# A change to a kernel

A Trainium2 kernel in raw Bass. Each change is traced through the code before it is run; then its result is given, and at the end why.

## The inputs

From the reference program:

~~~python
kernel_name = 'mk_flamingo_gated_d2_seqx_r8_09ebe9'
~~~

The reference program's inputs, by name, type and shape:

~~~text
x: float32 [2, 512, 128]
ctx_1024: float32 [2, 77, 128]
mask_Bx1xSxS2_ik1: int32 [2, 1, 512, 77]
g_xattn: float32 [2]
g_ffn: float32 [2]
L0_xattn_Wq: float32 [128, 128]
L0_xattn_bq: float32 [128]
L0_xattn_Wk: float32 [128, 128]
L0_xattn_bk: float32 [128]
L0_xattn_Wv: float32 [128, 128]
L0_xattn_bv: float32 [128]
L0_xattn_Wo: float32 [128, 128]
L0_xattn_bo: float32 [128]
L0_ffn_router_w: float32 [128, 8]
L0_ffn_w1: float32 [8, 128, 512]
L0_ffn_b1: float32 [8, 512]
L0_ffn_w2: float32 [8, 512, 128]
L0_ffn_b2: float32 [8, 128]
L0_ffn_sw1: float32 [128, 512]
L0_ffn_sb1: float32 [512]
L0_ffn_sw2: float32 [512, 128]
L0_ffn_sb2: float32 [128]
L1_xattn_Wv: float32 [128, 128]
L1_xattn_Wk: float32 [128, 128]
L1_xattn_Wq: float32 [128, 128]
L1_xattn_Wo: float32 [128, 128]
L1_xattn_bo: float32 [128]
L1_ffn_router_prob: float32 [4, 256, 4]
L1_ffn_norm_w: float32 [128]
L1_ffn_norm_b: float32 [128]
L1_ffn_q_w: float32 [128, 128]
L1_ffn_q_b: float32 [128]
L1_ffn_k_w: float32 [128, 128]
L1_ffn_k_b: float32 [128]
L1_ffn_v_w: float32 [128, 128]
L1_ffn_v_b: float32 [128]
L1_ffn_o_w: float32 [128, 128]
L1_ffn_o_b: float32 [128]
~~~

## The kernel

This version passes the check below. Parts that the changes do not touch are left out, as marked.

~~~python
from contextlib import ExitStack
import numpy as np
import concourse.bass as bass
from concourse import mybir
F32 = mybir.dt.float32
BF16 = mybir.dt.bfloat16
I32 = mybir.dt.int32
U32 = mybir.dt.uint32
ALU = mybir.AluOpType
ACT = mybir.ActivationFunctionType
AX = mybir.AxisListType
P = 128
B = 2
S = 512
D = 128
NT = B * S // P
TB = S // P
H = 16
DH = D // H
NK = 77
E = 8
F = 512
FC = F // P
CAP = 320
SLOTS = E * CAP
ST = SLOTS // P
NTOK = B * S
ROW = D + 1
H2 = 8
DH2 = D // H2
EPS = 1e-5
SHARED_SCALE = 0.1
BIG = float(2.0 ** 100)
NONE = 4096.0
FEPS = float(np.finfo(np.float32).eps)
QROW = NK
MROW = QROW + 6 * DH
MROW2 = 6 * DH2
QPART = (0, 0, 0, 1, 1, 2)
KPART = (0, 1, 2, 0, 1, 0)
HEADS_OF_WEIGHT = {"L0_xattn_Wq": H, "L0_xattn_Wk": H, "L1_xattn_Wq": H, "L1_xattn_Wk": H, "L1_ffn_q_w": 8, "L1_ffn_k_w": 8}
HEADS_OF = [H2 >> e for e in range(TB)]
NQ = [P * sum(h < n for n in HEADS_OF) for h in range(H2)]
PACKS = [[(0, 0), (1, 512), (4, 896)], [(2, 0), (3, 256), (5, 512), (6, 640), (7, 768)]]
PACK_W = [1024, 896]
PACK_AT = [0, 1024]
# ... lines 47 to 49 left out
O_AT = [[(0, 0)], [(1, 0), (4, 3 * P)], [(2, 0), (5, 2 * P), (6, 3 * P)], [(3, 0), (7, 2 * P)]]
WEIGHTS = ["L0_xattn_Wq", "L0_xattn_Wk", "L0_xattn_Wv", "L0_xattn_Wo",
           "L1_xattn_Wq", "L1_xattn_Wk", "L1_xattn_Wv", "L1_xattn_Wo",
           "L1_ffn_q_w", "L1_ffn_k_w", "L1_ffn_v_w", "L1_ffn_o_w"]
QK_ROWS = [("L0_xattn_bq", "L0_xattn_bk"), ("L1_ffn_q_b", "L1_ffn_k_b")]
ROWS = [("L0_ffn_b1", E * FC), ("L0_ffn_sb1", FC), ("L1_ffn_norm_w", 1), ("L1_ffn_norm_b", 1)]
ROW_AT = {"L0_xattn_bq": 0, "L0_xattn_bk": 1}
# ... lines 57 to 60 left out
NROWS = _n - 2
ROW_AT["L1_ffn_q_b"], ROW_AT["L1_ffn_k_b"] = _n, _n + 1
NCOLS = _n + 2
BC = ["L0_xattn_bv", "L0_xattn_bo", "L0_ffn_sb2", "L1_xattn_bo", "L1_ffn_v_b", "L1_ffn_o_b"]
BC_AT = {name: i for i, name in enumerate(BC)}
def work_jobs():
    jobs = []
    def add(who, *names):
        jobs.extend((name, who) for name in names)
    def cross_attention(L):
        add("dve", ("nT", L, 0))
        if L == "A":
            add("act", ("weights", 1), ("weights", 2), ("columns",))
        add("dve", ("pv", L, 0, 0), ("nT", L, 1))
        if L == "A":
            add("dve", ("kv", "C"))
        add("dve", *[("pv", L, 0, g) for g in range(1, 4)])
        add("dve", ("pv", L, 1, 0), ("onT", L, 0), ("pv", L, 1, 1), ("y", L, 0), ("pv", L, 1, 2), ("pv", L, 1, 3))
        add("act", ("xT", "B" if L == "A" else "D", 0), ("onT", L, 1))
# ... lines 80 to 99 left out
JOBS = work_jobs()
JOB = {name: n for n, (name, _) in enumerate(JOBS)}
def taken(n):
    who = JOBS[n][1]
    return who, sum(1 for _, w in JOBS[:n + 1] if w == who)
LN = {(L, b): 2 * i + b for i, L in enumerate("ABCD") for b in range(B)}
XI = {("A", 0): 0, ("A", 1): 1, ("C", 0): 2, ("C", 1): 3, ("D", 0): 4, ("D", 1): 5}
O_N = {(L, b, k): 4 * i + 2 * b + k + 1 for i, L in enumerate("AC") for b in range(B) for k in range(2)}
QM_UNITS = {"A": 16, "C": 16, "D": len(QM2)}
T_UNITS = 8
LEAD = 4
T_AFTER = {"A": (9, 11, 13, 15), "C": (9, 11, 13, 15), "D": (8, 10, 12, 14)}
def qm_index(L, b, u):
    before = {"A": 0, "C": 32, "D": 64}[L]
    return before + b * QM_UNITS[L] + u
def t_index(L, b, u):
    return ({"A": 0, "C": 2, "D": 4}[L] + b) * T_UNITS + u
def build(nc, a, out):
    with ExitStack() as ctx:
        def sb(name, shape, dt=F32):
            return ctx.enter_context(nc.sbuf_tensor(name, shape, dt))
        def sem(name):
            return ctx.enter_context(nc.semaphore(name))
        def dram(name, shape, dt):
            return nc.dram_tensor(name, shape, dt, kind="Internal").ap()
        qm = ctx.enter_context(nc.psum_tensor("qm", [P, 2, 512], F32))
        ts = ctx.enter_context(nc.psum_tensor("ts", [P, 4, 512], F32))
        wk = ctx.enter_context(nc.psum_tensor("wk", [P, 2, 512], F32))
# ... lines 128 to 143 left out
        mnegT = sb("mnegT", [NK, NTOK], BF16)
# ... lines 145 to 179 left out
        qst = sb("qst", [P, B, H, S], BF16)
# ... lines 181 to 234 left out
        dve = sem("dve_chain")
        pol = sem("pool_chain")
        mneg_ready, some_ready = sem("mneg_ready"), sem("some_ready")
        setup_mm, setup_ev = sem("setup_mm"), sem("setup_ev")
        tg_ready, tgs_ready, bias_ready = sem("tg_ready"), sem("tgs_ready"), sem("bias_ready")
        kv_mm, kparts_ready, vst_ready = sem("kv_mm"), sem("kparts_ready"), sem("vst_ready")
        kst_in = [sem(f"kst_in{i}") for i in range(2)]
        mask_rows_in = [sem(f"mask_rows_in{b}") for b in range(B)]
        var_ready, rstd_ready, xn_ready, xb_ready = sem("var_ready"), sem("rstd_ready"), sem("xn_ready"), sem("xb_ready")
        job_mm, job_dve, job_act = sem("job_mm"), sem("job_dve"), sem("job_act")
        qparts_ready, k2parts_ready, kpad = sem("qparts_ready"), sem("k2parts_ready"), sem("kpad")
        qst_in = [sem(f"qst_in{i}") for i in range(6)]
        k2st_in = [sem(f"k2st_in{i}") for i in range(2)]
        nst_in = [sem(f"nst_in{i}") for i in range(6)]
# ... lines 249 to 263 left out
        def done(*name):
            who, value = taken(JOB[name])
            return (job_dve if who == "dve" else job_act), value
        norm_w, norm_b = (col[:, ROW_AT[n]:ROW_AT[n] + 1] for n in ("L1_ffn_norm_w", "L1_ffn_norm_b"))
        EV_WEIGHTS, EV_SOME0, EV_CONTEXT, EV_MASK, EV_SOME1 = range(1, 6)
        def q_bank(L, b, u):
            n = qm_index(L, b, u)
            if b == 1 and u > T_AFTER[L][0] - 2:
                return qm[:, n % 2, :], 2
            return (qm if n % 4 < 2 else ts)[:, n % 4, :], 4
        def o_banks(b, k):
            return ts[:, 0:2, :] if b == 1 and k == 1 else qm[:, 0:2, :]
        def q_parts(L, b):
            return parts[1 if L != "D" and b == 1 else 0]
        C_IDENT, C_HALF, C_IDENTB, C_ONES, C_KST, C_KID, C_KST1, C_TRI, C_VST, C_IOTA, C_SIDX, C_KST2 = range(2, 14)
        x_dram = a["x"].rearrange("b (t p) d -> p b t d", p=P)
        out_dram = out.rearrange("b (t p) d -> p b t d", p=P)
        block = ctx.enter_context(nc.Block())
        @block.sync
        def _(sp):
            def bcast(name):
                return a[name].partition_broadcast(P)
            def row(name):
                src = a[name]
                src = src.rearrange("e (c p) -> (e c) p", p=D) if len(src.shape) == 2 else src.rearrange("(c p) -> c p", p=D)
                at = ROW_AT[name] - 2
                return rows[at:at + dict(ROWS)[name], :], src
            def weights(g):
                for i in range(4 * g, 4 * g + 4):
                    sp.dma_start(wn[:, i, :], a[WEIGHTS[i]]).then_inc(w_in[g], 16)
            def k_ones(L):
                for b in range(B):
                    sp.dma_start(kst[MROW:MROW + 3, L, :, b, 0:NK], onesb[0:3, 0:NK].unsqueeze(1).broadcast_to([3, H, NK])).then_inc(kst_in[L], 16)
            def mask_rows(b):
                c = slice(S * b, S * b + S)
                sp.dma_start(qst[0:NK, b, :, :], mnegT[:, c].unsqueeze(1).broadcast_to([NK, H, S])).then_inc(mask_rows_in[b], 16)
            def k_stack(L):
                sp.wait_ge(kparts_ready, L + 1)
                for j, part in enumerate(KPART):
                    sp.dma_start(kst[QROW + DH * j:QROW + DH * j + DH, L, :, :, :].rearrange("p h b k -> p h (b k)"),
                                 kparts[L][:, part, :, :].rearrange("p b k -> p (b k)")).then_inc(kst_in[L], 16)
            def q_stack(L, b):
                i = XI[L, b]
                dh, nh, row0 = (DH2, H2, 0) if L == "D" else (DH, H, QROW)
                for part in range(3):
                    sp.wait_ge(qparts_ready, 3 * i + part + 1)
                    for j in (j for j in range(6) if QPART[j] == part):
                        sp.dma_start(qst[row0 + dh * j:row0 + dh * j + dh, b, 0:nh, :], q_parts(L, b)[:, part, :]).then_inc(qst_in[i], 16)
            def k2_stack(b):
                for part in range(3):
                    sp.wait_ge(k2parts_ready, 3 * b + part + 1)
                    for j in (j for j in range(6) if KPART[j] == part):
                        sp.dma_start(kst2[DH2 * j:DH2 * j + DH2, b, :, :], parts[1][:, part, :]).then_inc(k2st_in[b], 16)
            def max_rows(L, b):
                i = XI[L, b]
                nh = H2 if L == "D" else H
                row = MROW2 if L == "D" else MROW
                sp.wait_ge(*done("nT", L, b))
                sp.dma_start(qst[row:row + 3, b, 0:nh, :], nsT[0:3 * nh, :]).then_inc(nst_in[i], 16)
            sp.dma_start(x[:, 0:TB, :], x_dram[:, 0]).then_inc(x_in[0], 16)
            sp.dma_start(mask_i[:, :, :], a["mask_Bx1xSxS2_ik1"].rearrange("b o (t p) k -> p (b o t) k", p=P)).then_inc(mask_in, 16)
            weights(0)
            sp.dma_start(ctx_sb[:, :, :], a["ctx_1024"].rearrange("b k d -> k b d")).then_inc(ctx_in, 16)
            for j, name in enumerate(QK_ROWS[0]):
                sp.dma_start(qk_rows[j:j + 1, 0, :], a[name].rearrange("(c p) -> c p", p=D)).then_inc(rows_in, 16)
            sp.dma_start(x[:, TB:NT, :], x_dram[:, 1]).then_inc(x_in[1], 16)
            for i, name in enumerate(BC[:2]):
                sp.dma_start(bc[:, BC_AT[name], :], bcast(name)).then_inc(bc_in, 16)
            sp.wait_ge(const, C_KST)
            k_ones(0)
            k_stack(0)
            sp.wait_ge(setup_ev, EV_MASK)
            mask_rows(0)
            q_stack("A", 0)
            mask_rows(1)
            q_stack("A", 1)
            sp.dma_start(gates_in[:, 0:2], bcast("g_xattn")).then_inc(gate_in, 16)
            sp.dma_start(gates_in[:, 2:4], bcast("g_ffn")).then_inc(gate_in, 16)
            weights(1)
            weights(2)
            for j, name in enumerate(QK_ROWS[1]):
                sp.dma_start(qk_rows[j:j + 1, 1, :], a[name].rearrange("(c p) -> c p", p=D)).then_inc(rows3_in, 16)
            for name, _ in ROWS:
                sp.dma_start(*row(name)).then_inc(rows2_in, 16)
            max_rows("A", 0)
            for name in BC[2:]:
                sp.dma_start(bc[:, BC_AT[name], :], bcast(name)).then_inc(bc2_in, 16)
            sp.wait_ge(const, C_KST1)
            k_ones(1)
            sp.dma_start(rw[:, :], a["L0_ffn_router_w"]).then_inc(moe_in[0], 16)
            sp.dma_start(sw1[:, :], a["L0_ffn_sw1"]).then_inc(moe_in[0], 16)
            sp.dma_start(sw2[:, :, :], a["L0_ffn_sw2"].rearrange("(c p) h -> p c h", p=P)).then_inc(moe_in[0], 16)
            max_rows("A", 1)
            k_stack(1)
            for e in range(E):
                sp.dma_start(w1[:, e, :], a["L0_ffn_w1"][e]).then_inc(moe_in[1], 16)
                sp.dma_start(w2[:, e, :, :], a["L0_ffn_w2"][e].rearrange("(c p) h -> p c h", p=P)).then_inc(moe_in[2], 16)
            sp.dma_start(b2[:, :, :], bcast("L0_ffn_b2")).then_inc(moe_in[2], 16)
            sp.wait_ge(fill_src, 1)
            sp.dma_start(xs_d.rearrange("(i p) r -> p i r", p=P), fill[:, :].unsqueeze(1).broadcast_to([P, ST, ROW])).then_inc(fill_xs, 16)
            sp.dma_start(y_d.rearrange("(c t p) d -> p (c t) d", p=P, t=NT), fill[:, 0:D].unsqueeze(1).broadcast_to([P, 2 * NT, D])).then_inc(fill_y, 16)
            sp.wait_ge(scat, 16 * 2 * NT)
            xs_v = xs_d.rearrange("(i p) r -> p i r", p=P)
# ... lines 367 to 371 left out
            for b in range(B):
                for c in range(2):
                    t = slice(TB * b, TB * b + TB)
                    sp.dma_start(y12[:, c, t, :], y_v[:, c, t, :]).then_inc(y_in[b], 16)
            for b in range(B):
# ... lines 377 to 389 left out
        def _(pool):
            n_own = [0]
            def own(ins):
                n_own[0] += 1
                ins.then_inc(pol, 1)
                pool.wait_ge(pol, n_own[0])
            pool.memset(ident[:, :], 0.0).then_inc(const, 1)
            pool.wait_ge(const, 1)
            pool.affine_select(out=ident[:, :], in_=ident[:, :], compare_op=ALU.not_equal, fill=1.0, base=0,
                               pattern=[[-1, P]], channel_multiplier=1).then_inc(const, 1)
            pool.memset(half[:, :], -0.5).then_inc(const, 1)
            pool.wait_ge(const, C_IDENT)
            pool.tensor_copy(identb[:, :], ident[:, :]).then_inc(const, 1)
            pool.memset(onesb[:, :], 1.0).then_inc(const, 1)
            def pow_rstd(L, b):
                n = 2 if L == "D" else 1
                pool.wait_ge(var_ready, LN[L, b] + 1)
                pool.tensor_tensor(rstd[:, b, 0:n, :], ve[:, b, 0:n, :],
                                   half[:, 0:n * TB].rearrange("p (n t) -> p n t", n=n), ALU.pow).then_inc(rstd_ready, 1)
            pool.wait_ge(const, C_HALF)
            pow_rstd("A", 0)
            pool.memset(kst[:, 0, :, :, :].rearrange("p h b k -> p (h b k)").bitcast(U32), 0).then_inc(const, 1)
            pow_rstd("A", 1)
            pool.wait_ge(const, C_KST)
            kid = kst[0:NK, 0, :, :, 0:NK].rearrange("p h b k -> p (h b) k")
            pool.affine_select(out=kid, in_=kid, compare_op=ALU.not_equal, fill=BIG, base=0,
                               pattern=[[0, H * B], [-1, NK]], channel_multiplier=1).then_inc(const, 1)
            pool.memset(kst[:, 1, :, :, :].rearrange("p h b k -> p (h b k)").bitcast(U32), 0).then_inc(const, 1)
            pool.affine_select(out=trib[:, :], in_=onesb[:, :], compare_op=ALU.is_gt, fill=0.0, base=0,
                               pattern=[[1, P]], channel_multiplier=-1).then_inc(const, 1)
            for L in range(2):
                own(pool.memset(vst[L][:, :, :, :], 0.0))
            for L in range(2):
                m = pool.memset(vst[L][0:NK, :, :, DH:DH + 1], 1.0)
                if L == 0:
                    own(m)
            m.then_inc(const, 1)
            pool.memset(fill[:, 0:D], 0.0)
            pool.memset(fill[:, D:ROW], NONE).then_inc(fill_src, 1)
            own(pool.iota(iota8i[:, :, :], pattern=[[0, NT], [1, E]], base=-E, channel_multiplier=0))
            own(pool.tensor_copy(iota8[:, :, :], iota8i[:, :, :]))
            own(pool.iota(toki[:, :], pattern=[[P, NT]], base=0, channel_multiplier=1))
            pool.tensor_copy(xn[:, :, D], toki[:, :]).then_inc(const, 1)
            own(pool.iota(sidx_i[:, :], pattern=[[0, ST // 5], [P, 5]], base=0, channel_multiplier=1))
            own(pool.tensor_copy(sidx[:, :], sidx_i[:, :]))
            own(pool.tensor_scalar(sidx_t[:, :], sidx[:, :], float(CAP), float(-CAP), ALU.is_ge, ALU.mult))
            pool.tensor_tensor(sidx[:, :], sidx[:, :], sidx_t[:, :], ALU.add).then_inc(const, 1)
            def x_bias(L, b, row, x_ready, value):
                pool.wait_ge(x_ready, value)
                t = slice(TB * b, TB * b + TB)
                pool.tensor_tensor(xb[:, t, :], x[:, t, :], bc[:, row, :].unsqueeze(1).broadcast_to([P, TB, D]),
                                   ALU.add).then_inc(xb_ready, 1)
            pool.wait_ge(rows3_in, 32)
# ... lines 443 to 498 left out
        def _(pe):
            def wait_bank(n):
                if n >= 2:
                    who, value = taken(n - 2)
                    pe.wait_ge(job_dve if who == "dve" else job_act, value)
                return wk[:, n % 2, :]
            def transposes_x(L, b):
                w = wait_bank(JOB["xT", L, b])
                for t in range(TB):
                    pe.wait_ge(xn_ready, TB * LN[L, b] + t + 1)
                    m = pe.transpose(w[:, P * t:P * t + P], xn[:, TB * b + t, 0:D], ident[:, :])
                m.then_inc(job_mm, 1)
            def x_cols(b, t=None):
                return xT[:, S * b:S * b + S] if t is None else xT[:, S * b + P * t:S * b + P * t + P]
            def wait_taken(name):
                pe.wait_ge(*done(*name))
            def project_q(L, b):
                w = wait_bank(JOB["q", L, b])
                wait_taken(("xT", L, b))
                pe.matmul(w, wT[:, 0 if L == "A" else 4, :], x_cols(b), start=True, stop=True).then_inc(job_mm, 1)
            def project_d(b, name):
                w = wait_bank(JOB[name, "D", b])
                wait_taken(("xT", "D", b))
                if name == "v":
                    for t in range(TB):
                        m = pe.matmul(w[:, P * t:P * t + P], x_cols(b, t), wT[:, 10, :], start=True, stop=True)
                else:
                    m = pe.matmul(w, wT[:, 8 if name == "q" else 9, :], x_cols(b), start=True, stop=True)
                m.then_inc(job_mm, 1)
            def scores_q(L, b, u):
# ... lines 529 to 532 left out
                if u == 0:
                    pe.wait_ge(qst_in[XI[L, b]], 96)
                    if L == "A":
                        pe.wait_ge(mask_rows_in[b], 16)
                        pe.wait_ge(kst_in[0], 16 * 8)
                        pe.wait_ge(const, C_KID)
# ... lines 539 to 554 left out
            def transposes_max(L, b):
                nh = 3 * (H2 if L == "D" else H)
                w = wait_bank(JOB["nT", L, b])
                pe.wait_ge(nsp_ready, XI[L, b] + 1)
                wb = w.bitcast(BF16)
                src = nsp[:, :, :, :].rearrange("p t s h -> p (t s h)")
                for t in range(TB):
                    m = pe.transpose(wb[0:nh, P * t:P * t + P], src[:, nh * t:nh * t + nh], identb[:, :])
                m.then_inc(job_mm, 1)
            def scores_t(L, b, u):
                n = t_index(L, b, u)
                if u == 0:
                    pe.wait_ge(nst_in[XI[L, b]], 16)
                if b == 0 and u < 2:
                    pe.wait_ge(qm_max, qm_index(L, 1, T_AFTER[L][0] - 2) + 1)
# ... lines 570 to 583 left out
            def values(L, b, g):
                w = wait_bank(JOB["pv", L, b, g])
                if b == 0 and g == 0:
                    pe.wait_ge(vst_ready, 2)
                pe.wait_ge(t_exp, t_index(L, b, 2 * g + 1) + 1)
                for j in range(4):
                    h = 4 * g + j
                    m = pe.matmul(w[32 * j:32 * j + 32, :], vst[0 if L == "A" else 1][:, b, h, :], pr[:, h, :],
                                  start=True, stop=True)
                m.then_inc(job_mm, 1)
            def values_d(b, kt):
                bank = wk[:, JOB["pv", "D", 0] % 2, :] if b == 0 else qm[:, 0, :]
                if kt == 0:
                    if b == 0:
                        wait_bank(JOB["pv", "D", 0])
                    wait_taken(("v", "D", b))
                pe.wait_ge(t_exp, t_index("D", b, 2 * kt + 1) + 1)
# ... lines 601 to 611 left out
            def token_major(L, b, k):
                wait_taken(("pv", L, b, 2 * k + 1))
                if (b, k) in ((0, 1), (1, 0)):
                    pe.wait_ge(o_taken, O_N[L, b, k] - 1)
                for i in range(2):
                    for t in range(TB):
                        m = pe.transpose(o_banks(b, k)[:, i, P * t:P * t + P], oT[:, 2 * k + i, P * t:P * t + P], ident[:, :])
                m.then_inc(o_mm, 1)
            def channel_major(L, b):
                w = wait_bank(JOB["onT", L, b])
                pe.wait_ge(o_taken, O_N[L, b, 1])
                for t in range(TB):
                    m = pe.transpose(w[:, P * t:P * t + P], on[:, t, :], ident[:, :])
                m.then_inc(job_mm, 1)
            def project_out(L, b):
                w = wait_bank(JOB["y", L, b])
                wait_taken(("onT", L, b))
                for t in range(TB):
                    m = pe.matmul(w[:, P * t:P * t + P], onT[:, P * t:P * t + P], wT[:, 3 if L == "A" else 7, :],
                                  start=True, stop=True)
                m.then_inc(job_mm, 1)
            def token_major_d(b):
                w = wait_bank(JOB["oT", "D", b, 0])
                if b == 0:
                    wait_taken(("pv", "D", 0))
                else:
                    pe.wait_ge(pv1_taken, 1)
                for t in range(TB):
                    n = P if t < TB - 1 else 96
                    m = pe.transpose(w[:, P * t:P * t + n], oT[0:n, 0, P * t:P * t + P], ident[0:n, 0:n])
                m.then_inc(job_mm, 1)
            def channel_major_d(b):
                w = wait_bank(JOB["onT", "D", b])
                wait_taken(("oT", "D", b, 0))
                for e in range(TB):
                    n = D >> e
                    m = pe.transpose(w[0:n, P * e:P * e + P], on[:, e, 0:n], ident[:, :])
                m.then_inc(job_mm, 1)
            def project_out_d(b):
                w = wait_bank(JOB["y", "D", b])
                wait_taken(("onT", "D", b))
                for e in range(TB):
                    n = D >> e
                    m = pe.matmul(w[:, P * e:P * e + n], onT[0:n, P * e:P * e + P], wT[0:n, 11, 0:n], start=True, stop=True)
                m.then_inc(job_mm, 1)
            def later_weights():
                for g in (1, 2):
                    w = wait_bank(JOB["weights", g])
                    pe.wait_ge(w_in[g], 64)
                    for i in range(4):
                        m = pe.transpose(w[:, P * i:P * i + P], wn[:, 4 * g + i, :], ident[:, :])
                    m.then_inc(job_mm, 1)
                w = wait_bank(JOB["columns",])
                pe.wait_ge(rows2_in, 16 * len(ROWS))
                pe.wait_ge(perm_ready[1], 1)
                pe.transpose(w[:, 2:2 + NROWS], rows[:, :], ident[0:NROWS, 0:NROWS])
                pe.transpose(w[:, 2 + NROWS:NCOLS], qk_perm[:, 1, :], ident[0:2, 0:2]).then_inc(job_mm, 1)
            def logits(b):
                w = wait_bank(JOB["logits", b])
                wait_taken(("xT", "B", b))
                if b == 0:
                    pe.wait_ge(moe_in[0], 48)
                for t in range(TB):
                    m = pe.matmul(w[:, E * t:E * t + E], x_cols(b, t), rw[:, :], start=True, stop=True)
                m.then_inc(job_mm, 1)
            def positions(c):
                w = wait_bank(JOB["pos", c])
                pe.wait_ge(hot_ready, c + 1)
                chosen = hotb[:, c, :, :].rearrange("p t e -> p (t e)")
                wv = w[:, 0:NT * E].rearrange("p (t e) -> p t e", t=NT)
                pe.matmul(w[:, 0:NT * E], trib[:, :], chosen, start=True, stop=False, skip_group_check=True)
                for t in range(NT - 1):
                    m = pe.matmul(wv[:, t + 1:, :], onesb[:, :], hotb[:, c, t, :].unsqueeze(1).broadcast_to([P, NT - 1 - t, E]),
                                  start=False, stop=(c == 1 and t == NT - 2), skip_group_check=True)
                if c == 0:
                    m = pe.matmul(w[:, NT * E:2 * NT * E], onesb[:, :], chosen, start=False, stop=True, skip_group_check=True)
                m.then_inc(job_mm, 1)
            def key_product(k_out, layer):
                return pe.matmul(k_out, wT[:, 4 * layer + 1, :], ctxT[:, :], start=True, stop=True)
            def value_products(v_out, layer):
                for b in range(B):
                    m = pe.matmul(v_out[:, P * b:P * b + P], ctxT[:, NK * b:NK * b + NK], wT[:, 4 * layer + 2, :],
                                  start=True, stop=True)
                return m
            def some_rows(b, bank):
                pe.wait_ge(some_ready, 1)
                for t in range(TB):
                    tt = TB * b + t
                    m = pe.matmul(bank[:, P * t:P * t + P], some_b[:, tt:tt + 1].broadcast_to([P, P]), identb[:, :], start=True, stop=True)
                m.then_inc(setup_mm, 1)
            def keys_and_values_c():
                w = wait_bank(JOB["kv", "C"])
                wait_taken(("weights", 1))
                key_product(w[:, 0:B * NK], 1)
                value_products(w[0:NK, 2 * P:4 * P], 1).then_inc(job_mm, 1)
            def scores_and_maxima(L):
                for u in range(QM_UNITS[L]):
# ... lines 709 to 749 left out
            pe.wait_ge(const, C_IDENT)
            pe.wait_ge(w_in[0], 64)
            for i in range(4):
                m = pe.transpose(ts[:, 0, P * i:P * i + P], wn[:, i, :], ident[:, :])
            m.then_inc(setup_mm, 1)
            pe.wait_ge(const, C_IDENTB)
            some_rows(0, qm[:, 1, :])
            pe.wait_ge(perm_ready[0], 1)
            pe.wait_ge(ctx_in, 16)
            pe.transpose(ts[:, 1, 0:2], qk_perm[:, 0, :], ident[0:2, 0:2])
            for b in range(B):
                m = pe.transpose(ts[:, 1, P + NK * b:P + NK * b + NK], ctx_sb[:, b, :], ident[0:NK, 0:NK])
            m.then_inc(setup_mm, 1)
            transposes_x("A", 0)
            pe.wait_ge(setup_ev, EV_CONTEXT)
            key_product(ts[:, 2, 0:B * NK], 0).then_inc(kv_mm, 1)
            project_q("A", 0)
            pe.wait_ge(mneg_ready, 1)
            for t in range(NT):
                m = pe.transpose(qm[:, 0, :].bitcast(BF16)[0:NK, P * t:P * t + P], mneg[:, t, :], identb[:, :])
            m.then_inc(setup_mm, 1)
            transposes_x("A", 1)
            some_rows(1, ts[:, 3, :])
            project_q("A", 1)
            value_products(ts[0:NK, 2, 2 * P:4 * P], 0).then_inc(kv_mm, 1)
            pe.wait_ge(setup_ev, EV_SOME1)
            pe.wait_ge(vst_ready, 2)
            pe.wait_ge(kparts_ready, 1)
            cross_attention("A")
            project_out("A", 1)
            logits(0)
            transposes_x("B", 1)
            logits(1)
            def hidden(n, lhs, rhs, width):
                if n >= 4:
                    pe.wait_ge(hid_act, n - 3)
                elif n == 0:
                    pe.wait_ge(t_exp, t_index("A", 1, T_UNITS - 1) + 1)
                pe.matmul(ts[:, n % 4, 0:width], lhs, rhs, start=True, stop=True).then_inc(hid_mm, 1)
            for c in range(FC):
                for b in range(B):
                    hidden(2 * c + b, sw1[:, P * c:P * c + P], x_cols(b), S)
                if c < 2:
                    positions(c)
            for b in range(B):
                pe.wait_ge(hid_act, 2 * FC)
# ... lines 796 to 802 left out
            for n in range(ST // 4):
                w = wait_bank(JOB["xg", n])
                pe.wait_ge(xg_in[n], 16)
                for j in range(4):
                    m = pe.transpose(w[:, P * j:P * j + P], xg[:, 4 * n + j, 0:D], ident[:, :])
                m.then_inc(job_mm, 1)
            def expert_hidden(e):
                if e == 0:
                    pe.wait_ge(moe_in[1], 16 * E)
                who, value = taken(JOB["xg", (CAP * (e + 1) - 1) // 512])
                pe.wait_ge(job_act, value)
                for c in range(FC):
                    hidden(2 * FC + FC * e + c, w1[:, e, P * c:P * c + P], xgT[:, CAP * e:CAP * e + CAP], CAP)
            def expert_out(i):
                n = 2 + i
                pe.wait_ge(out_ev, n - 1)
                k, r = 2 * (i // 5), i % 5
                pieces = {0: [(k, 0, P, 0)], 1: [(k, P, P, 0)], 2: [(k, 2 * P, 64, 0), (k + 1, 0, 64, 64)],
                          3: [(k + 1, 64, P, 0)], 4: [(k + 1, 64 + P, P, 0)]}[r]
                for e, s0, m_, p0 in pieces:
                    pe.wait_ge(hid_act, 2 * FC + FC * e + FC)
                    for c in range(FC):
                        m = pe.matmul(qm[p0:p0 + m_, n % 2, 0:D], he[:, e % 3, c, s0:s0 + m_], w2[:, e, c, :],
                                      start=(c == 0), stop=(c == FC - 1))
                m.then_inc(out_mm, 1)
# ... lines 828 to 874 left out
        def _(act):
            def job(name):
                n = JOB[name]
                act.wait_ge(job_mm, n + 1)
                return wk[:, n % 2, :]
            def take_weights(g, w):
                nh = HEADS_OF_WEIGHT[WEIGHTS[4 * g]]
                act.activation(wT[:, 4 * g:4 * g + 2, :].rearrange("p i (d h) -> p i h d", h=nh),
                               w[:, 0:2 * P].rearrange("p (i h d) -> p i h d", i=2, h=nh), ACT.Copy)
                return act.activation(wT[:, 4 * g + 2:4 * g + 4, :].rearrange("p i d -> p (i d)"), w[:, 2 * P:4 * P], ACT.Copy)
            def take_xT(L, b):
                w = job(("xT", L, b))
                dst = xT[:, S * b:S * b + S]
                if L == "D":
                    act.wait_ge(xT_zero, b + 1)
                    for t in range(TB):
                        n = D >> t
                        m = act.activation(dst[0:n, P * t:P * t + P], w[0:n, P * t:P * t + P], ACT.Identity,
                                           scale=norm_w[0:n], bias=norm_b[0:n])
                    m.then_inc(job_act, 1)
                else:
                    act.activation(dst, w, ACT.Copy).then_inc(job_act, 1)
            def take_onT(L, b):
                act.activation(onT[:, :], job(("onT", L, b)), ACT.Copy).then_inc(job_act, 1)
            def take_qk(L, b, name):
                w = job((name, L, b))
                if name == "q":
# ... lines 902 to 906 left out
                    else:
                        act.wait_ge(qst_in[XI[{("C", 0): ("A", 0), ("D", 0): ("C", 0), ("D", 1): ("D", 0)}[L, b]]], 96)
                else:
                    dst, high, ready, before = kf2, parts[1][:, 0, :], k2parts_ready, 3 * b
                    scale, bias = float(D) ** -0.5, bk2[:, 0:1]
                    if b == 0:
                        act.wait_ge(bk2_ready, 1)
                    act.wait_ge(qst_in[XI["C", 1]] if b == 0 else k2st_in[0], 96)
                if before > 0:
                    act.wait_ge(ready, before)
# ... lines 917 to 922 left out
            def exps(L, b, u):
# ... lines 924 to 926 left out
                if L == "D":
                    kt, k = u // 2, u % 2
                    if b == 1 and u % 2 == 0:
                        if kt < TB - 1:
                            act.wait_ge(pr_used, kt + 1)
                        else:
                            act.wait_ge(job_mm, JOB["pv", L, 0] + 1)
                    act.activation(pr2[:, kt, PACK_AT[k]:PACK_AT[k] + PACK_W[k]], src[:, 0:PACK_W[k]], ACT.Exp).then_inc(t_exp, 1)
                else:
                    if b == 1 and u % 2 == 0:
                        act.wait_ge(job_mm, JOB["pv", L, 0, u // 2] + 1)
                    act.activation(pr[:, 2 * u:2 * u + 2, :].rearrange("p h n -> p (h n)"), src, ACT.Exp).then_inc(t_exp, 1)
            act.wait_ge(setup_mm, 1)
            take_weights(0, ts[:, 0, :]).then_inc(setup_ev, 1)
            act.wait_ge(setup_mm, 2)
            act.activation(someB[:, 0:S], qm[:, 1, :], ACT.Copy).then_inc(setup_ev, 1)
            act.wait_ge(setup_mm, 3)
            act.activation(ctxT[:, :], ts[:, 1, P:P + B * NK], ACT.Copy)
            act.activation(col[:, 0:2], ts[:, 1, 0:2], ACT.Copy).then_inc(setup_ev, 1)
            take_xT("A", 0)
            act.wait_ge(setup_mm, 4)
            act.activation(mnegT[:, :], qm[:, 0, :].bitcast(BF16)[0:NK, :], ACT.Copy).then_inc(setup_ev, 1)
            take_xT("A", 1)
            act.wait_ge(setup_mm, 5)
            act.activation(someB[:, S:2 * S], ts[:, 3, :], ACT.Copy).then_inc(setup_ev, 1)
            act.wait_ge(gate_in, 32)
            act.activation(tg[:, :], gates_in[:, :], ACT.Tanh).then_inc(tg_ready, 1)
# ... lines 954 to 956 left out
            def attention(L):
                for b in range(B):
                    for u in range(T_UNITS):
                        exps(L, b, u)
# ... lines 961 to 966 left out
            for n in range(2 * FC):
                c, b = n // 2, n % 2
                act.wait_ge(hid_mm, n + 1)
                k = ROW_AT["L0_ffn_sb1"] + c
                act.activation(hs[:, c, S * b:S * b + S], ts[:, n % 4, :], ACT.Silu, bias=col[:, k:k + 1]).then_inc(hid_act, 1)
            for n in range(ST // 4):
                w = job(("xg", n))
                act.activation(xgT[:, 512 * n:512 * n + 512], w, ACT.Copy).then_inc(job_act, 1)
            for e in range(E):
# ... lines 976 to 978 left out
                for c in range(FC):
                    n = 2 * FC + FC * e + c
                    act.wait_ge(hid_mm, n + 1)
                    k = ROW_AT["L0_ffn_b1"] + FC * e + c
                    act.activation(he[:, e % 3, c, :], ts[:, n % 4, 0:CAP], ACT.Silu, bias=col[:, k:k + 1]).then_inc(hid_act, 1)
            for b in range(B):
                take_xT("C", b)
# ... lines 986 to 996 left out
        def _(v):
            n_own = [0]
            def own(ins):
                n_own[0] += 1
                ins.then_inc(dve, 1)
                v.wait_ge(dve, n_own[0])
            def job(name):
                n = JOB[name]
                v.wait_ge(job_mm, n + 1)
                return wk[:, n % 2, :]
            def norm_stats(L, b):
                for t in range(TB):
                    m = v.bn_stats(stats[:, t, :], x[:, TB * b + t, :])
                own(m)
                for t in range(TB):
                    m = v.bn_aggr(mv[:, b, t, :], stats[:, t, :])
                own(m)
                if L == "D":
                    v.tensor_scalar(ve[:, b, 1, :], mv[:, b, :, 1], 1.0 + EPS, EPS * EPS, ALU.mult, ALU.add)
                v.tensor_scalar(ve[:, b, 0, :], mv[:, b, :, 1], EPS, None, ALU.add).then_inc(var_ready, 1)
            def norm(L, b):
                v.wait_ge(rstd_ready, LN[L, b] + 1)
                for t in range(TB):
                    v.tensor_scalar(xn[:, TB * b + t, 0:D], x[:, TB * b + t, :], mv[:, b, t, 0:1],
                                    rstd[:, b, 1 if L == "D" else 0, t:t + 1], ALU.subtract, ALU.mult).then_inc(xn_ready, 1)
            def split3(src, rest, dst, ready, before=None):
                def part(ins, s):
                    if before is None:
                        own(ins)
                    else:
                        ins.then_inc(ready, 1)
                        v.wait_ge(ready, before + s + 1)
                part(v.tensor_copy(dst[0], src), 0)
                own(v.tensor_tensor(rest, src, dst[0], ALU.subtract))
                part(v.tensor_copy(dst[1], rest), 1)
                v.tensor_tensor(dst[2], rest, dst[1], ALU.subtract).then_inc(ready, 1)
            def take_q(L, b):
                i = XI[L, b]
                w = job(("q", L, b))
                v.wait_ge(setup_ev, EV_CONTEXT if b == 0 else EV_SOME1)
                k = ROW_AT["L0_xattn_bq"]
                v.scalar_tensor_tensor(qf[:, :], w, col[:, k:k + 1], someB[:, S * b:S * b + S], ALU.add, ALU.mult).then_inc(job_dve, 1)
                v.wait_ge(*done("q", L, b))
                split3(qf[:, :], qr[:, :], [q_parts(L, b)[:, s, :] for s in range(3)], qparts_ready, 3 * i)
            def split_rest(L, b, name):
                src, dst, ready, before = ((qf[:, :], q_parts(L, b), qparts_ready, 3 * XI[L, b]) if name == "q" else
                                           (kf2, parts[1], k2parts_ready, 3 * b))
                v.wait_ge(ready, before + 1)
                own(v.tensor_tensor(qr[:, :], src, dst[:, 0, :], ALU.subtract))
                v.tensor_copy(dst[:, 1, :], qr[:, :]).then_inc(ready, 1)
                v.wait_ge(ready, before + 2)
                v.tensor_tensor(dst[:, 2, :], qr[:, :], dst[:, 1, :], ALU.subtract).then_inc(ready, 1)
                v.wait_ge(ready, before + 3)
            def take_v2(b):
                w = job(("v", "D", b))
                v.tensor_tensor(vst2[:, b, :, :, 0:DH2], w.rearrange("p (t h d) -> p t h d", t=TB, d=DH2),
                                bc[:, BC_AT["L1_ffn_v_b"], :].rearrange("p (h d) -> p h d", d=DH2).unsqueeze(1).broadcast_to([P, TB, H2, DH2]),
                                ALU.add).then_inc(job_dve, 1)
            def take_max(L, b, u):
                n = qm_index(L, b, u)
                v.wait_ge(qm_mm, n + 1)
                if L == "D":
                    e, h = QM2[u]
                    dst = nmx[:, :, :].rearrange("p t h -> p (t h)")[:, H2 * e + h:H2 * e + h + 1]
                    v.tensor_reduce(dst, q_bank(L, b, u)[0], AX.X, ALU.max, negate=True).then_inc(qm_max, 1)
                else:
                    t, g = u // 4, u % 4
                    v.tensor_reduce(nmx[:, t, 4 * g:4 * g + 4], q_bank(L, b, u)[0][:, 0:4 * NK].rearrange("p (h k) -> p h k", k=NK),
                                    AX.X, ALU.max, negate=True).then_inc(qm_max, 1)
            def split_max(L, b):
                i = XI[L, b]
                nh = H2 if L == "D" else H
                v.wait_ge(qm_max, qm_index(L, b, QM_UNITS[L] - 1) + 1)
                if L == "D":
                    src = nmx[:, :, :].rearrange("p t h -> p (t h)")[:, 0:TB * nh].rearrange("p (t h) -> p t h", h=nh)
                    rest = nmr[:, :, :].rearrange("p t h -> p (t h)")[:, 0:TB * nh].rearrange("p (t h) -> p t h", h=nh)
                    sp_ = nsp[:, :, :, :].rearrange("p t s h -> p (t s h)")[:, 0:TB * 3 * nh].rearrange("p (t s h) -> p t s h", s=3, h=nh)
                else:
                    src, rest, sp_ = nmx[:, :, :], nmr[:, :, :], nsp[:, :, :, :]
                split3(src, rest, [sp_[:, :, s, :] for s in range(3)], nsp_ready)
            def take_nT(L, b):
                i = XI[L, b]
                nh = H2 if L == "D" else H
                if i >= 1:
                    v.wait_ge(nst_in[i - 1], 16)
                w = job(("nT", L, b))
                v.tensor_copy(nsT[0:3 * nh, :], w.bitcast(BF16)[0:3 * nh, 0:S]).then_inc(job_dve, 1)
            def take_pv(L, b, g):
                if L == "D":
                    if b == 0:
                        w, taken_sem = job(("pv", "D", 0)), job_dve
                    else:
                        w, taken_sem = qm[:, 0, :], pv1_taken
                        v.wait_ge(pv1_mm, 1)
                    v.tensor_copy(oT[:, 0, 0:3 * P], w[:, 0:3 * P])
                    v.tensor_copy(oT[0:96, 0, 3 * P:4 * P], w[0:96, 3 * P:4 * P]).then_inc(taken_sem, 1)
                else:
                    w = job(("pv", L, b, g))
                    v.tensor_copy(oT[:, g, :], w).then_inc(job_dve, 1)
            def take_onT(L, b):
                w = job(("onT", L, b))
                if L == "D":
                    for e in range(TB):
                        n = D >> e
                        m = v.tensor_copy(onT[0:n, P * e:P * e + P], w[0:n, P * e:P * e + P])
                    m.then_inc(job_dve, 1)
                else:
                    v.tensor_copy(onT[:, :], w).then_inc(job_dve, 1)
            def divide(L, b, k):
# ... lines 1106 to 1109 left out
                for i in range(2):
                    g = 2 * k + i
                    m = v.tensor_tensor(on[:, :, 32 * g:32 * g + 32].rearrange("p t (j d) -> p t j d", d=DH),
                                        w[:, i, :].rearrange("p (t j r) -> p t j r", t=TB, r=32)[:, :, :, 0:DH],
                                        rden[:, 16 * i:16 * i + 16].rearrange("p (t j) -> p t j", t=TB).unsqueeze(3).broadcast_to(
                                            [P, TB, 4, DH]), ALU.mult)
                m.then_inc(o_taken, 1)
                v.wait_ge(o_taken, n)
            def divide_d(b):
# ... lines 1119 to 1122 left out
                for n0, k, dst in ((0, 8, on[:, 0:2, 0:64].rearrange("p t (j d) -> p t j d", d=DH2)),
# ... lines 1124 to 1128 left out
                    if k == 8:
                        src, by = src.rearrange("p (t j) d -> p t j d", t=2), by.rearrange("p (t j) -> p t j", t=2).unsqueeze(3)
                    else:
                        by = by.unsqueeze(2)
                    m = v.tensor_tensor(dst, src, by.broadcast_to([P] + ([2, 4] if k == 8 else [k]) + [DH2]), ALU.mult)
                m.then_inc(job_dve, 1)
            def residual(L, b):
# ... lines 1136 to 1142 left out
                else:
                    g = 0 if L == "A" else 1
                    t = slice(TB * b, TB * b + TB)
                    m = v.scalar_tensor_tensor(x[:, t, :].rearrange("p t d -> p (t d)"), w, tg[:, g:g + 1],
                                               xb[:, t, :].rearrange("p t d -> p (t d)"), ALU.mult, ALU.add)
                m.then_inc(job_dve, 1)
                v.wait_ge(*done("y", L, b))
            def take_k(L):
                k_in = (ts[:, 2, :] if L == 0 else wk[:, JOB["kv", "C"] % 2, :])[:, 0:B * NK]
                k = ROW_AT["L0_xattn_bk"]
                if L == 1:
                    v.wait_ge(qst_in[XI["A", 1]], 96)
                    v.memset(kparts[1][:, :, :, NK:P], 0.0).then_inc(kpad, 1)
                v.wait_ge(kpad, L + 1)
                if L == 0:
                    v.wait_ge(kv_mm, 1)
                    own(v.tensor_scalar(kf[:, :], k_in, col[:, k:k + 1], float(DH) ** -0.5, ALU.add, ALU.mult))
                else:
                    v.wait_ge(job_mm, JOB["kv", "C"] + 1)
                    own(v.tensor_scalar(kf[:, :], k_in, float(DH) ** -0.5, None, ALU.mult))
                split3(kf[:, :].rearrange("p (b k) -> p b k", b=B), kr[:, :].rearrange("p (b k) -> p b k", b=B),
                       [kparts[L][:, s, :, 0:NK] for s in range(3)], kparts_ready)
            def take_v(L):
                v_in = (ts[0:NK, 2, :] if L == 0 else wk[0:NK, JOB["kv", "C"] % 2, :])[:, 2 * P:4 * P]
                v.wait_ge(const, C_VST)
                if L == 0:
                    v.wait_ge(kv_mm, 2)
                    v.wait_ge(bc_in, 32)
                for b in range(B):
                    src = v_in[:, P * b:P * b + P].rearrange("p (h d) -> p h d", d=DH)
                    dst = vst[L][0:NK, b, :, 0:DH]
                    if L == 0:
                        bv = bc[0:NK, BC_AT["L0_xattn_bv"], :].rearrange("p (h d) -> p h d", d=DH)
                        m = v.tensor_tensor(dst, src, bv, ALU.add)
                        m.then_inc(vst_ready, 1)
                    elif b == 0:
                        v.tensor_copy(dst, src)
                    else:
                        v.tensor_copy(dst, src).then_inc(job_dve, 1)
            def maxima(L):
                for u in range(QM_UNITS[L]):
                    take_max(L, 0, u)
                split_max(L, 0)
                for u in range(LEAD):
                    take_max(L, 1, u)
# ... lines 1188 to 1202 left out
            def take_logits(b):
                w = job(("logits", b))
                lv = w[:, 0:TB * E].rearrange("p (t e) -> p t e", e=E)
                t = slice(TB * b, TB * b + TB)
                own(v.tensor_reduce(best[:, t], lv, AX.X, ALU.max))
                v.tensor_tensor(lg[:, t, :], lv, best[:, t].unsqueeze(2).broadcast_to([P, TB, E]), ALU.subtract).then_inc(job_dve, 1)
            def cross_attention(L, following):
                maxima(L)
# ... lines 1211 to 1259 left out
            def choose(src, c):
                own(v.tensor_reduce(g12[:, c, :], src, AX.X, ALU.max))
                own(v.tensor_tensor(cand[:, :, :], src, wide(g12[:, c, :]), ALU.is_equal))
                own(v.tensor_tensor(cand[:, :, :], cand[:, :, :], iota8[:, :, :], ALU.mult))
                own(v.tensor_reduce(first[:, :], cand[:, :, :], AX.X, ALU.min))
                v.tensor_tensor(hotb[:, c, :, :], iota8[:, :, :], wide(first[:, :]), ALU.is_equal).then_inc(hot_ready, 1)
                v.tensor_tensor(hot[:, c, :, :], iota8[:, :, :], wide(first[:, :]), ALU.is_equal)
                own(v.tensor_scalar(s12[:, c, :], first[:, :], float(CAP), float(CAP * E), ALU.mult, ALU.add))
            def slots(c):
# ... lines 1269 to 1275 left out
                else:
                    v.tensor_tensor(rt[:, c, :, :], wv, n1[:, :].unsqueeze(1).broadcast_to([P, NT, E]), ALU.add).then_inc(job_dve, 1)
                    v.wait_ge(*done("pos", 1))
                    own(v.tensor_tensor(rt[:, c, :, :], rt[:, c, :, :], hot[:, c, :, :], ALU.mult))
# ... lines 1280 to 1324 left out
            def combine(b):
                v.wait_ge(y_in[b], 32)
                for t in range(TB * b, TB * b + TB):
                    m = v.scalar_tensor_tensor(xb[:, t, :], y12[:, 0, t, :], g12[:, 0, t:t + 1], xb[:, t, :], ALU.mult, ALU.add)
                own(m)
                for t in range(TB * b, TB * b + TB):
                    m = v.scalar_tensor_tensor(x[:, t, :], y12[:, 1, t, :], g12[:, 1, t:t + 1], xb[:, t, :], ALU.mult, ALU.add)
                m.then_inc(x_moe, 1)
                v.wait_ge(x_moe, b + 1)
# ... lines 1334 to 1360 left out
INS = ["x", "ctx_1024", "mask_Bx1xSxS2_ik1", "g_xattn", "g_ffn", "L0_xattn_Wq", "L0_xattn_bq", "L0_xattn_Wk",
# ... lines 1362 to 1365 left out
def kernel(**inputs):
# ... lines 1367 to 1370 left out
    for name in INS:
        arr = np.ascontiguousarray(inputs[name])
        arrays[f"in_{name}"] = arr
        args[name] = nc.dram_tensor(f"in_{name}", arr.shape, mybir.dt.from_np(arr.dtype), kind="ExternalInput").ap()
    out = nc.dram_tensor("out_x", (B, S, D), F32, kind="ExternalOutput").ap()
# ... lines 1376 to 1379 left out
~~~

## The check

Each version is built for the chip and then run in the instruction-level simulator with its race detector on. The run must end, and the outputs must be finite and agree with the reference within bounds. A version can fail by a data race, a semaphore race, a deadlock, NaN or inf, wrong values, a read of memory that it has not written, or a refusal by the build. The simulator fills memory that was never written with NaN and refuses most reads of bytes that still belong to an earlier tile. The race detector takes semaphore waits and drains, with what follows from them, as order. Queue order serves between TensorE's matmuls and transposes, except in the row-tile case below; on another engine it does not order a compute instruction's write after an earlier compute instruction's read, whatever the distance. It also counts as data races, when nothing orders them, two engines on one PSUM bank and 32-partition quadrant, reads included; two matmuls from different row tiles of one tiling mode into one bank and quadrant; and two Pool instructions in which different Q7 cores both read or both write the same 16 partitions, the cores being counted from each operand's start partition. A wait on an engine's compute instruction covers its earlier compute instructions. Most reads of SBUF or PSUM bytes last written under another tensor's name are refused, padding included.

## Change 1, to the kernel above

~~~diff
--- before.py
+++ after.py
@@ -294,9 +294,6 @@
             def k_ones(L):
                 for b in range(B):
                     sp.dma_start(kst[MROW:MROW + 3, L, :, b, 0:NK], onesb[0:3, 0:NK].unsqueeze(1).broadcast_to([3, H, NK])).then_inc(kst_in[L], 16)
-            def mask_rows(b):
-                c = slice(S * b, S * b + S)
-                sp.dma_start(qst[0:NK, b, :, :], mnegT[:, c].unsqueeze(1).broadcast_to([NK, H, S])).then_inc(mask_rows_in[b], 16)
             def k_stack(L):
                 sp.wait_ge(kparts_ready, L + 1)
                 for j, part in enumerate(KPART):
@@ -332,10 +329,7 @@
             sp.wait_ge(const, C_KST)
             k_ones(0)
             k_stack(0)
-            sp.wait_ge(setup_ev, EV_MASK)
-            mask_rows(0)
             q_stack("A", 0)
-            mask_rows(1)
             q_stack("A", 1)
             sp.dma_start(gates_in[:, 0:2], bcast("g_xattn")).then_inc(gate_in, 16)
             sp.dma_start(gates_in[:, 2:4], bcast("g_ffn")).then_inc(gate_in, 16)
@@ -410,11 +404,18 @@
             pow_rstd("A", 0)
             pool.memset(kst[:, 0, :, :, :].rearrange("p h b k -> p (h b k)").bitcast(U32), 0).then_inc(const, 1)
             pow_rstd("A", 1)
+            def mask_rows(b):
+                c = slice(S * b, S * b + S)
+                pool.dma_start(qst[0:NK, b, :, :], mnegT[:, c].unsqueeze(1).broadcast_to([NK, H, S])).then_inc(mask_rows_in[b], 16)
+            pool.wait_ge(setup_ev, EV_MASK)
+            mask_rows(0)
             pool.wait_ge(const, C_KST)
             kid = kst[0:NK, 0, :, :, 0:NK].rearrange("p h b k -> p (h b) k")
             pool.affine_select(out=kid, in_=kid, compare_op=ALU.not_equal, fill=BIG, base=0,
                                pattern=[[0, H * B], [-1, NK]], channel_multiplier=1).then_inc(const, 1)
             pool.memset(kst[:, 1, :, :, :].rearrange("p h b k -> p (h b k)").bitcast(U32), 0).then_inc(const, 1)
+            pool.wait_ge(qst_in[XI["A", 0]], 96)
+            mask_rows(1)
             pool.affine_select(out=trib[:, :], in_=onesb[:, :], compare_op=ALU.is_gt, fill=0.0, base=0,
                                pattern=[[1, P]], channel_multiplier=-1).then_inc(const, 1)
             for L in range(2):
@@ -768,10 +769,10 @@
             for t in range(NT):
                 m = pe.transpose(qm[:, 0, :].bitcast(BF16)[0:NK, P * t:P * t + P], mneg[:, t, :], identb[:, :])
             m.then_inc(setup_mm, 1)
+            value_products(ts[0:NK, 1, 2 * P:4 * P], 0).then_inc(kv_mm, 1)
             transposes_x("A", 1)
             some_rows(1, ts[:, 3, :])
             project_q("A", 1)
-            value_products(ts[0:NK, 2, 2 * P:4 * P], 0).then_inc(kv_mm, 1)
             pe.wait_ge(setup_ev, EV_SOME1)
             pe.wait_ge(vst_ready, 2)
             pe.wait_ge(kparts_ready, 1)
@@ -1163,7 +1164,7 @@
                 split3(kf[:, :].rearrange("p (b k) -> p b k", b=B), kr[:, :].rearrange("p (b k) -> p b k", b=B),
                        [kparts[L][:, s, :, 0:NK] for s in range(3)], kparts_ready)
             def take_v(L):
-                v_in = (ts[0:NK, 2, :] if L == 0 else wk[0:NK, JOB["kv", "C"] % 2, :])[:, 2 * P:4 * P]
+                v_in = (ts[0:NK, 1, :] if L == 0 else wk[0:NK, JOB["kv", "C"] % 2, :])[:, 2 * P:4 * P]
                 v.wait_ge(const, C_VST)
                 if L == 0:
                     v.wait_ge(kv_mm, 2)
~~~

### Trace

1. Hunks in order.
   - Hunk 1 deletes the SP helper `mask_rows`.
   - Hunk 2 deletes SP's `wait_ge(setup_ev, EV_MASK)` and both `mask_rows` calls around `q_stack("A", 0)`.
   - Hunk 3 adds `mask_rows` on Pool: a wait on `setup_ev` and DMA b=0 before `kid`, then a wait on `qst_in[0]` >= 96 and DMA b=1 before `trib`. Buffers are `qst` and `mnegT`.
   - Hunk 4 moves the layer-0 value products ahead of `transposes_x("A", 1)`, from `ts` bank 2 to bank 1, same `kv_mm`.
   - Hunk 5 points `take_v(0)` at `ts` bank 1.

2. Removed SP wait. `q_stack("A", 0)` writes `qst` rows 77 to 124, and each part still has `wait_ge(qparts_ready, 3 * i + part + 1)`. The mask rows are 0 to 76, so the two DMA groups are disjoint. The gate, weight and row loads that follow do not read `mnegT`.

3. Legality and source of the new DMA. `mnegT` and `qst` are both BF16 in SBUF and the partition step is dim 0, [77,16,512] on both sides. Each run is 1 KiB, 77 x 16 = 1232 runs. The Trainium skill's DMA page lets GpSimd issue plain copies, with all 16 engines posting the increment, so each call gives 16. ACT writes `mnegT` with the fourth `setup_ev` increment, and EV_MASK is 4. PE keeps `pe.wait_ge(mask_rows_in[b], 16)`. The bytes are ready before the DMA and awaited before use.

4. Does the first Pool wait form a cycle? `const` stands at 6 by then: ident 1, 2; half 3; identb 4; onesb 5; kst 6. Both `pow_rstd("A", ...)` calls are already issued. PE needs C_IDENT=2 and C_IDENTB=4 before the mask transposes, and `xn_ready` through the first rstd. It also needs `perm_ready[0]`, `some_ready` and `mneg_ready`, whose producers are in lines left out.

5. Could Pool produce those later? Its printed instructions up to `pool.wait_ge(rows3_in, 32)` increment none of them. SP loads those rows only after `q_stack("A", 1)`, which needs `take_q("A", 1)`, hence PE past the mask transposes. Pool production after that wait would have locked the passing code, so these producers are elsewhere. The same reasoning covers `kpad` value 1, since SP's `k_stack(0)` comes before that load. `C_KST`=6 also precedes the new wait.

6. Does the wait for `qst_in[0]` >= 96 deadlock against C_VST? It needs six DMAs of `q_stack("A", 0)`: parts 0, 1 and 2 issue 3+2+1, giving 96. SP must first pass `kparts_ready` >= 1, and DVE must finish `take_q("A", 0)`. DVE's `take_v(0)` needs `const` 10, which Pool gives only after this wait, so DVE order matters.

7. That order follows from the old program. `take_v` needed `kv_mm` 2, issued after `project_q("A", 1)`. Its job is n=3, so `wait_bank` waits for job 1, taken in `take_q("A", 0)`, whose split follows at once. Likewise the old value products wrote bank 2, which `take_k(0)` reads; a race-free pass requires that read before a DVE instruction PE awaits there, through `xn_ready` or that job. So `take_k` and `take_q("A", 0)` both precede `take_v`. Other DVE setup waits are unseen and not guessed; no printed edge closes a cycle.

8. Bank 1 reuse. The new output is 77 partitions, columns 256 to 511; the context transposes reached column 128+154=282, so 256 to 281 overlap. PE already passed `wait_ge(setup_ev, EV_CONTEXT)`, whose ACT increment follows both bank-1 reads. `ctxT` and `wT` are ready under the same wait. Both products use `start=True`; neither accumulates, so clearing the other's bits loses nothing.

9. DVE reading bank 1 while PE continues: PE next uses `wk` and `ts` bank 3, and ACT reads bank 3. Any later bank-1 score write follows `pe.wait_ge(vst_ready, 2)`, raised by the two `take_v` additions. `kv_mm` still rises keys first, values second, so threshold 1 cannot be met by the values. `take_k` keeps bank 2 to itself until `kparts_ready`.

10. Pool neighbours. `kid` touches rows 0 to 76 of `kst`, `k_ones(0)` rows 125 to 127. `trib` reads `onesb`, covered by the C_KST wait. `const` numbering is unchanged, as the DMAs use `mask_rows_in`. Phase D's later overwrite of mask rows follows PE's awaited scores through the data chain.

11. Forecast: a pass. The riskiest additions are Pool's `qst_in` wait, closed by `take_q("A", 0)` necessarily preceding `take_v(0)`, and bank 1, closed by EV_CONTEXT and `vst_ready`. Residual doubt lies in setup lines left out.

Verdict before the run: it passes the check (chance of passing: 85 in 100).

### Result

The version passed the check.

## Why change 1 passed

A near version failed with a data race:

~~~text
PsumBankConflict: PSUM bank conflict (core 0): PE WRITE(ts) and the earlier DVE READ(ts) both use PSUM bank 4, partitions 0-31, and nothing orders them: the earlier instruction is DVE instruction #23 and engine PE is only synchronized with DVE instructions through #22.
[cut]
~~~

From that version to this one:

~~~diff
--- before.py
+++ after.py
@@ -770,5 +770,5 @@
                 m = pe.transpose(qm[:, 0, :].bitcast(BF16)[0:NK, P * t:P * t + P], mneg[:, t, :], identb[:, :])
             m.then_inc(setup_mm, 1)
-            value_products(ts[0:NK, 2, 2 * P:4 * P], 0).then_inc(kv_mm, 1)
+            value_products(ts[0:NK, 1, 2 * P:4 * P], 0).then_inc(kv_mm, 1)
             transposes_x("A", 1)
             some_rows(1, ts[:, 3, :])
@@ -1165,5 +1165,5 @@
                        [kparts[L][:, s, :, 0:NK] for s in range(3)], kparts_ready)
             def take_v(L):
-                v_in = (ts[0:NK, 2, :] if L == 0 else wk[0:NK, JOB["kv", "C"] % 2, :])[:, 2 * P:4 * P]
+                v_in = (ts[0:NK, 1, :] if L == 0 else wk[0:NK, JOB["kv", "C"] % 2, :])[:, 2 * P:4 * P]
                 v.wait_ge(const, C_VST)
                 if L == 0:
~~~

The easiest place to break was the early value products. PE now issues them before `transposes_x("A", 1)`, so PE has passed fewer of its waits on DVE.

The near version wrote `ts[0:NK, 2, 2 * P:4 * P]`, the bank that `take_k(0)` reads through `k_in = (ts[:, 2, :] ...`. With `qm` taking two banks first, `ts` index 2 agrees with the message's PSUM bank 4. PE was synchronized through DVE #22 and the read was #23. The message prints no source line, so #23 is likely the `kf` `tensor_scalar` of `take_k(0)`. In the starting kernel the same write stood after `transposes_x("A", 1)` and `project_q("A", 1)`; since that kernel passes, one of PE's waits on DVE there must cover that read, though the DVE order that would show which is left out.

This version writes `ts[0:NK, 1, 2 * P:4 * P]`, and `take_v` reads there. Bank 1's earlier readers are ACT's `ctxT` and `col` copies; `pe.wait_ge(setup_ev, EV_CONTEXT)` precedes the write, and that increment sits on the second copy. PE's attention starts only after `pe.wait_ge(vst_ready, 2)`, which both `take_v` additions must raise.

The deciding rule, from the check and the message, is that different columns of one bank and quadrant still conflict. The Trainium skill's PSUM page says the same of the hardware.

The trace in hindsight. Steps 8 and 9 decided it: EV_CONTEXT is 3 and covers both ACT reads of bank 1, the column overlap is 256 to 281, and two additions give `vst_ready` 2. Step 7 already saw that bank 2 depended on PE's later waits, which the near version's message bears out.

Step 7 inferred job numbers from left-out `work_jobs`, step 9 left-out score lines, and steps 4 and 5 unseen setup producers. The pass settles for the simulator the doubt about Pool's `qst_in` wait and those setup lines; nothing was run on a chip.

To carry over. When a matmul is moved earlier past PE's waits on another engine, list every reader of its PSUM bank, other columns included, and check that a wait still ahead of the matmul covers each one.
